# A change to a kernel

A Trainium2 kernel in raw Bass for eight cores. Each change is traced through the code before it is run; then its result is given, and at the end why.

## The inputs

From the reference program:

~~~python
kernel_name = 'mk_recurrent_d1_jaxref_1024_a2216e'
def setup_inputs(seed: int = 0):
    np.random.seed(seed)
    _w = jnp.asarray
    def _L0_attn_setup():
        import jax, jax.numpy as jnp
        import numpy as np
        import math
        from functools import partial
        N_HEAD = 16
        CHUNK = 64
        key = jax.random.key(seed)
        ks = jax.random.split(key, 5)
        B, T, D = (4, 4096, 1024)
        s = 0.02
        return {'x': jax.random.normal(ks[0], (B, T, D), jnp.float32), 'Wq': jax.random.normal(ks[1], (D, D), jnp.float32) * s, 'Wk': jax.random.normal(ks[2], (D, D), jnp.float32) * s, 'Wv': jax.random.normal(ks[3], (D, D), jnp.float32) * s, 'Wo': jax.random.normal(ks[4], (D, D), jnp.float32) * s, 'alpha_raw': jnp.zeros((1, N_HEAD, 1, 1), jnp.float32), 'beta_raw': jnp.zeros((1, N_HEAD, 1, 1), jnp.float32)}
    _L0_attn_in = _L0_attn_setup()
    def _L0_ffn_setup():
        import math
        import jax, jax.numpy as jnp
        import numpy as np
        B, T, D = (4, 4096, 1024)
        H = 16
        HD = D // H
        CAP = int(4096 * 0.125)
        DFF = int(D * 4 * 2 / 3)
        EPS = 1e-06
        def rmsnorm(x, g):
            return x * jax.lax.rsqrt(jnp.mean(x * x, axis=-1, keepdims=True) + EPS) * g
        key = jax.random.key(seed)
        ks = jax.random.split(key, 9)
        s = lambda k, shape: jax.random.normal(k, shape, jnp.float32) * 0.02
        return {'x': jax.random.normal(ks[0], (B, T, D), jnp.float32), 'w_router': s(ks[1], (D,)), 'W_qkv': s(ks[2], (3 * D, D)), 'W_out': s(ks[3], (D, D)), 'g1': jnp.ones((D,), jnp.float32), 'g2': jnp.ones((D,), jnp.float32), 'W1': s(ks[4], (DFF, D)), 'W2': s(ks[5], (DFF, D)), 'W3': s(ks[6], (D, DFF))}
    _L0_ffn_in = _L0_ffn_setup()
    _d = {
        "L0_attn_x": _L0_attn_in["x"],
        "L0_attn_Wq": _L0_attn_in["Wq"],
        "L0_attn_Wk": _L0_attn_in["Wk"],
        "L0_attn_Wv": _L0_attn_in["Wv"],
        "L0_attn_Wo": _L0_attn_in["Wo"],
        "L0_attn_alpha_raw": _L0_attn_in["alpha_raw"],
        "L0_attn_beta_raw": _L0_attn_in["beta_raw"],
        "L0_ffn_w_router": _L0_ffn_in["w_router"],
        "L0_ffn_W_qkv": _L0_ffn_in["W_qkv"],
        "L0_ffn_W_out": _L0_ffn_in["W_out"],
        "L0_ffn_g1": _L0_ffn_in["g1"],
        "L0_ffn_g2": _L0_ffn_in["g2"],
        "L0_ffn_W1": _L0_ffn_in["W1"],
        "L0_ffn_W2": _L0_ffn_in["W2"],
        "L0_ffn_W3": _L0_ffn_in["W3"],
    }
    _x0 = _d["L0_attn_x"]
    _d["L0_attn_x"] = jax.random.normal(jax.random.fold_in(jax.random.key(seed), 1), (16, 2048, 1024), dtype=_x0.dtype)
    del _x0
    return _d
~~~

## The kernel

This version passes the check below. Parts that the changes do not touch are left out, as marked.

~~~python
from contextlib import ExitStack
import numpy as np
import concourse.bass as bass
import concourse.mybir as mybir
from concourse.bass_utils import run_bass_kernel_spmd
from concourse.bass_core_rust import IndirectOffsetOnAxis
F32 = mybir.dt.float32
BF16 = mybir.dt.bfloat16
I32 = mybir.dt.int32
U8 = mybir.dt.uint8
AF = mybir.ActivationFunctionType
ALU = mybir.AluOpType
# ... lines 13 to 15 left out
class Arena:
# ... lines 17 to 20 left out
    def mark(self):
        return self.off
    def reset(self, mark=0):
        self.off = mark
    def al(self, shape, dtype):
        sz = DTSZ[dtype]
        free = 1
        for d in shape[1:]:
            free *= d
        nb = free * sz
        off = (self.off + 127) & ~127
        assert off + nb <= self.nbytes, f"arena overflow: need {nb} at {off}, cap {self.nbytes}"
        self.off = off + nb
        v = self.ap[:, off:off + nb].bitcast(dtype)
        if len(shape) == 3:
            v = v.rearrange("p (a b) -> p a b", a=shape[1])
        elif len(shape) == 4:
            v = v.rearrange("p (a b c) -> p a b c", a=shape[1], b=shape[2])
        if shape[0] < 128:
            v = v[0:shape[0]]
        return v
class Signals:
# ... lines 43 to 48 left out
    def up(self, name, inst, by=1):
        inst.then_inc(self.sem[name], by)
        self.n[name] += by
    def mark(self, label, name):
        self.at[label] = (self.sem[name], self.n[name])
    def of(self, *label):
        return self.at.get(label, (None, 0))
# ... lines 56 to 58 left out
    def _call(self, *args, **kw):
        return self
# ... lines 61 to 69 stand in the diff
}
def build_program(cfg):
    T = cfg["T"]
    R = cfg["R"]
    D = 1024
    H = 16
    DH = 64
    C = 64
    NCH = T // C
    NT = T // 128
    CAP = T // 4
    NCAP = CAP // 128
# ... lines 82 to 89 stand in the diff
    nc = bass.Bass("TRN2", target_bir_lowering=False, detect_race_conditions=True)
    def ext(name, shape, dt=F32):
        return nc.dram_tensor(name, shape, dt, kind="ExternalInput").ap()
    def internal(name, shape, dt=F32):
        return nc.dram_tensor(name, shape, dt, kind="Internal").ap()
    x_in = ext("x", [R, T, D])
# ... lines 96 to 99 left out
    wqkvT_d = ext("wqkvT", [D, 3 * D])
    woutT_d = ext("woutT", [D, D])
    g12_d = ext("g12", [128, 2, D])
    w12_d = ext("w12", [KFF, 128, 8, 256])
    w3T_d = ext("w3T", [DFFP, D])
# ... lines 105 to 112 left out
    y_out = nc.dram_tensor("y", [R, T, D], F32, kind="ExternalOutput").ap()
    xnb_dram = internal("xnb_dram", [R, T, D], BF16)
    idx_dram = [internal(f"idx_dram{i}", [CAP, 1], I32) for i in range(R)]
# ... lines 116 to 122 stand in the diff
    w3b_dram = internal("w3b_dram", [DFFP, D], BF16)
    ctx = ExitStack()
    def sbf(n, s, d=F32):
        return ctx.enter_context(nc.sbuf_tensor(n, s, d))
    with ctx:
# ... lines 128 to 144 left out
        rstd_sb = [sbf(f"rstd_sb{i}", [128, NT]) for i in range(R)]
        nmr_sb = [sbf(f"nmr_sb{i}", [128, NT]) for i in range(R)]
# ... lines 147 to 150 left out
        rki32 = [sbf(f"rki32_{i}", [128, NT], I32) for i in range(R)]
        idx_sb = [sbf(f"idx_sb{i}", [128, NCAP], I32) for i in range(R)]
# ... lines 153 to 161 left out
        ar = Arena(AR[:], ARENA_KB * 1024)
        wk_sb = ar.al([128, 8, D], BF16)
        wv_sb = ar.al([128, 8, D], BF16)
        wq_sb = ar.al([128, 8, D], BF16)
        wo_sb = ar.al([128, 8, D], BF16)
        base = ar.mark()
        xnT = [ar.al([128, 8, 512], BF16) for _ in range(3)]
        qT_sb = [ar.al([128, NP, 512], BF16) for _ in range(2)]
# ... lines 170 to 196 left out
        tie_t = [ar.al([128, 128], BF16) for _ in range(2)]
        ar.reset(beside)
        xe_t = [ar.al([128, D], F32) for _ in range(4)]
# ... lines 200 to 213 stand in the diff
        qkT_sb = ar.al([128, 16, CAP], BF16)
# ... lines 215 to 246 stand in the diff
                    e.wait_ge(s, value)
        def rows(j):
            return slice(j * 128, (j + 1) * 128)
# ... lines 250 to 257 left out
        def over(cols8):
            return cols8.unsqueeze(2).to_broadcast([128, NP, C])
# ... lines 260 to 270 stand in the diff
                return []
            return {25: [(0, 0)], 26: [(0, 1)], 27: [(0, 2)], 28: [(0, 3)], 31: [(1, 0), (1, 1)]}.get(n, [])
        def load(e, name, out, in_, *label):
            sig.up(name, e.dma_start(out=out, in_=in_), 16)
            sig.mark(label, name)
# ... lines 276 to 280 left out
        def load_window(e, r, w):
            for j in range(4 * w, 4 * w + 4):
                e.wait_ge(*of("xnb stored", r, j))
            if w >= 3:
                e.wait_ge(*of("vproj mm", r, WIN * (w - 2) - 1))
            for kt in range(8):
                sig.up(f"w{w}", e.dma_start(out=xnT[w % 3][:, kt, :], in_=xnb_dram[r, cols(w), rows(kt)],
                                            transpose=True), 16)
            sig.mark(("xnT", r, w), f"w{w}")
# ... lines 290 to 292 left out
        def store_selected(e, r, qb):
            e.wait_ge(*of("p h", r, qb))
            load(e, f"xs{qb}", xsel_dram[r, rows(qb), :], x_t[qb][:], "xsel stored", r, qb)
            load(e, f"hs{qb % 2}", hb_dram[r, rows(qb), :], xnb_t[qb % 2][:], "h stored", r, qb)
        def load_index(e, r):
            e.wait_ge(*of("index", r))
# ... lines 299 to 328 stand in the diff
            if r:
# ... lines 330 to 345 stand in the diff
            for o in range(3):
                ff_slab(e, r, o)
            e.wait_ge(*of("f v mm", r, NCAP - 1, 1))
            for a in range(2):
                load(e, "qk1", wA_sb[:, :, cols(a)], wqkv[:, :, a, 1, :], "f wqk", r, 1)
            e.wait_ge(*of("f qk mm", r, 3, 1))
            load(e, "wou", wB_sb[:], woutb_dram.rearrange("(k p) o -> p k o", p=128), "wout", r)
# ... lines 353 to 360 stand in the diff
            load(e, "w32", w3_sb[1][0][:], w3[:, 0:16, cols(1)], "w3", r, 1, 0)
            for o in range(SLABS, KFF):
                ff_slab(e, r, o)
        def sync_program(e):
# ... lines 365 to 380 left out
            e.wait_ge(*of("score", 0, NT - 1))
            for j in range(4):
                load_x(e, 1, j)
            for n in range(NCH):
# ... lines 385 to 393 left out
                if n == 13:
                    load_index(e, 0)
# ... lines 396 to 401 stand in the diff
            for qb in range(NCAP):
                store_selected(e, 1, qb)
# ... lines 404 to 436 stand in the diff
            sig.mark(label, "po")
        def scale_kv(e, r, n):
# ... lines 439 to 451 left out
        def scale_E(e, r, j):
            w = 128 * (j % 4 + 1)
            e.wait_ge(*of("f rec", r, j))
            po_done(e.tensor_tensor(E_sb[j % 4][:, :, 0:w], E_sb[j % 4][:, :, 0:w],
# ... lines 456 to 469 stand in the diff
            sig.up("sc", e.indirect_dma_start(
                out=idx_dram[r], out_offset=IndirectOffsetOnAxis(rki32[r][:, j:j + 1], 0),
                in_=tok_sb[r][:, j:j + 1], in_offset=None, bounds_check=last, oob_is_err=False), 16)
            sig.mark(("index", r), "sc")
        def gather_rows(e, r, last):
            e.wait_ge(*of("idx", r))
            for qb in range(NCAP):
                if r:
                    e.wait_ge(*of("xsel stored", 0, qb))
                else:
                    e.wait_ge(*of("score", 1, NT - NCAP + qb))
                    e.wait_ge(*of("xnb", 1, NT - NCAP + qb))
                sig.up(f"xg{r}", e.indirect_dma_start(
                    out=x_t[qb][:], out_offset=None, in_=x_in.rearrange("r t d -> (r t) d"),
# ... lines 484 to 496 stand in the diff
            last_x = e.alloc_register("last_x")
            e.reg_mov(last_x, R * T - 1)
            for name, w, d in (("wk", wk_sb, wqkvT3_d[1]), ("wv", wv_sb, wqkvT3_d[2]),
                               ("wq", wq_sb, wqkvT3_d[0]), ("wo", wo_sb, woT_d)):
                sig.up(name, e.dma_start(out=w[:], in_=d.rearrange("(k p) o -> p k o", p=128)), 16)
                sig.mark((name,), name)
# ... lines 503 to 513 stand in the diff
                if n == 22:
                    gather_rows(e, 0, last_x)
# ... lines 516 to 518 left out
                if n == 30:
                    gather_rows(e, 1, last_x)
            barrier(e, "gpsimd", "feed forward")
# ... lines 522 to 539 stand in the diff
            sig.mark(label, "ac")
# ... lines 541 to 544 left out
        def inverse_root(e, key, out, tmp, in_, *label):
            e.wait_ge(*of(key, *label))
            ac_done(e.activation(tmp, in_, AF.Ln), key, "ln", *label)
            e.wait_ge(*of(key, "ln", *label))
# ... lines 549 to 552 left out
        def ln_rows(e, r, j):
            c = slice(j, j + 1)
            e.wait_ge(*of("nmr", r, j))
            if j >= 2:
                e.wait_ge(*of("xnb stored", r, j - 2))
            elif r:
                e.wait_ge(*of("xnb stored", 0, NT - 2 + j))
            ac_done(e.activation(xnb_t[j % 2][:], x_t[j % 4][:], AF.Identity, bias=nmr_sb[r][:, c],
                                 scale=rstd_sb[r][:, c]), "xnb", r, j)
# ... lines 562 to 577 left out
        def copy_s(e, r, m, nn):
            if m >= 2:
                e.wait_ge(*of("s stored", r, m - 2))
            ac_copy(e, ("s", r, m, nn), st_sb[m % 2][:, cols(nn)], VB, ("wo mm", r, m, nn))
        def copy_NL(e, r, n, li):
            out = NUL_sb[n % 2][(li + 1) % 2]
            ac_copy(e, ("L", r, n, li), out[:, 2, :, :], blk(L_B), ("L mm", r, n, li))
            if li < 4:
                ac_copy(e, ("N", r, n, li), out[:, 0, :, :], NU_B[:, :, 0, :], ("U mm", r, n, li))
            sig.mark(("NL", r, n, li), "ac")
        def copy_co(e, r, n):
            ac_copy(e, ("co", r, n), coT_sb[(n // 2) % 2][:, :, half(n % 2)], blk(VB), ("out mm", r, n))
        def ac_chunk(e, r, n):
            ahead = n + 1 < NCH
            tiles = ahead_of(n) if r == 0 else ()
# ... lines 593 to 608 stand in the diff
                ac_copy(e, ("Mn", r, n), Mn_sb[:], blk(GB), ("Mn mm", r, n))
            if tiles:
# ... lines 611 to 624 stand in the diff
                inverse_root(e, "p mean", prs_sb[:, qb, 5:6], prs_sb[:, qb, 4:5], prs_sb[:, qb, 3:4], b, qb)
            if r == 0 and n in SPREAD:
                q = SPREAD.index(n)
                if q == 0:
                    e.wait_ge(*of("counts", 0, NT - 1))
# ... lines 630 to 634 left out
            ac_copy(e, ("attnT", r, n), attnT_sb[:], blk(AB), ("attnT mm", r, n))
        def ac_chunks_end(e, r):
            copy_s(e, r, NT - 2, 1)
# ... lines 638 to 650 stand in the diff
                ac_done(e.activation(qkT_sb[:, 8 * a + hp, :], pb[0], AF.Copy, scale=1.0 if a else 0.125),
# ... lines 652 to 654 left out
            for j in range(NF + 3):
                if j < NF:
# ... lines 657 to 660 left out
                    elif r:
                        e.wait_ge(*of("gp stored", r - 1))
                    for i in range(2):
                        ac_done(e.activation(E_sb[j % 4][:, i, 0:w], pbW[1 + j % 2][:, 512 * i:512 * i + w], AF.Exp,
                                             bias=fmax_sb[j % 4][:, i:i + 1], accum_out=fsum_sb[j % 4][:, i:i + 1]),
# ... lines 666 to 671 left out
            for qb in range(NCAP):
# ... lines 673 to 676 left out
                ac_copy(e, ("f2 hT", r, qb), hT_sb[:, :, rows(qb)], tr_bank(qb), ("f2 mm", r, qb))
            for o in range(KFF):
                e.wait_ge(*of("w1 mm", r, o))
# ... lines 680 to 685 stand in the diff
        def scalar_program(e):
# ... lines 687 to 700 left out
            barrier(e, "scalar", "feed forward")
            ac_feed_forward(e, 0)
            ac_feed_forward(e, 1)
            barrier(e, "scalar", "second")
# ... lines 705 to 714 stand in the diff
            sig.mark(label, "dv")
        def statistics(e, bn, mv, ve, x, key, *label):
            for h in range(2):
                dv_done(e.bn_stats(bn[:, h, :], x[:, cols(h)]), key, "bn", *label)
            e.wait_ge(*of(key, "bn", *label))
            dv_done(e.bn_aggr(mv, bn.rearrange("p a b -> p (a b)")), key, "mv", *label)
            e.wait_ge(*of(key, "mv", *label))
# ... lines 722 to 725 left out
        def ln_score(e, r, j):
            if j >= 2:
                e.wait_ge(*of("score", r, j - 2))
            elif r:
                e.wait_ge(*of("score", 0, NT - 1))
# ... lines 731 to 736 left out
        def score_quarter(e, r, q):
# ... lines 738 to 752 left out
            elif r:
                e.wait_ge(*of("spread", 0, T // 512 - 1))
# ... lines 755 to 757 left out
        def count_before(e, r, j):
            mine = sc_sb[r][:, j:j + 1]
            e.wait_ge(*of("sbcast", r, T // 512 - 1))
# ... lines 761 to 774 left out
        def ranks(e, r):
            e.wait_ge(*of("counts", r, NT - 1))
# ... lines 777 to 790 left out
        def select_rows(e, r, qb):
# ... lines 792 to 795 left out
            if qb >= 2:
                e.wait_ge(*of("h stored", r, qb - 2))
            elif r:
                e.wait_ge(*of("h stored", 0, qb + 2))
            else:
                e.wait_ge(*of("xnb stored", 1, NT - 2 + qb))
# ... lines 802 to 814 left out
        def mask_G(e, r, n):
            e.wait_ge(*of("G mm", r, n))
            dv_done(e.tensor_tensor(NUL_sb[n % 2][0][:, 0:3:2, :, :].rearrange("p a h c -> p a (h c)"),
                                    GB.unsqueeze(1).to_broadcast([128, 2, 512]),
# ... lines 819 to 825 stand in the diff
            if li == 1:
                e.wait_ge(*of("ka", r, n))
            if li < 4:
                e.wait_ge(*of("N", r, n, li))
            dv_done(e.tensor_tensor(after, NU_B[:, :, 1, :], before, ALU.add), "U", r, n, li)
# ... lines 831 to 857 left out
        def beside_late(e, n):
# ... lines 859 to 869 left out
            if n == 24:
# ... lines 871 to 901 stand in the diff
                norm_k(e, r, n + 1)
            e.wait_ge(*of("s max", r, n))
# ... lines 904 to 927 stand in the diff
            for qb in range(NCAP):
# ... lines 929 to 953 left out
            for qb in range(NCAP):
                for nn in range(2):
                    e.wait_ge(*of("wout mm", r, qb, nn))
# ... lines 957 to 964 left out
            for o in range(KFF):
                e.wait_ge(*of("w2 mm", r, o))
                e.wait_ge(*of("silu", r, o))
                dv_done(e.tensor_tensor(gT_sb[:, o, :], pb[2 * (o % 2) + 1], su_sb[o % 2][:], ALU.mult), "gT", r, o)
# ... lines 969 to 973 left out
        def vector_program(e):
# ... lines 975 to 995 left out
            barrier(e, "vector", "feed forward")
            dv_feed_forward(e, 0)
            dv_feed_forward(e, 1)
            barrier(e, "vector", "second")
# ... lines 1000 to 1009 stand in the diff
            sig.mark(label, "pe")
        def products(e, out, lhsT, rhs, first, starts=(0,)):
# ... lines 1012 to 1031 left out
        def kproj(e, r, n, part):
            if part == 0:
                e.wait_ge(*of("wk"))
                e.wait_ge(*of("xnT", r, n // WIN))
                if n >= 2 and (n - 2) // WIN + 1 < NCH // WIN:
                    e.wait_ge(*of("q", r, (n - 2) // WIN + 1, (n - 2) % WIN))
# ... lines 1038 to 1040 left out
        def vproj(e, r, n, part):
            if part == 0:
                e.wait_ge(*of("wv"))
# ... lines 1044 to 1047 left out
                pe_done(inst, "vproj mm", r, n)
        def qproj(e, r, w, hp):
# ... lines 1050 to 1059 stand in the diff
            if n >= 2:
                e.wait_ge(*of("Mn", r, n - 1))
# ... lines 1062 to 1065 left out
        def level(e, r, n, li):
            tile = NUL_sb[n % 2][li % 2]
            N, U, L = [tile[:, a, :, :] for a in range(3)]
            e.wait_ge(*of("NL", r, n, li - 1))
            if li < 5:
                pe_done(products(e, blk(L_B), N, L, True), "L mm", r, n, li)
            if li:
                e.wait_ge(*of("U", r, n, li - 1))
            elif n:
                e.wait_ge(*of("U", r, n - 1, LV - 1))
            if li < 4:
                inst = products(e, NU_B, L, tile[:, 0:2, :, :].rearrange("p a h c -> p h a c"), True, (0, 4))
            else:
                inst = products(e, NU_B[:, :, 1, :], L, U, True, (0, 4))
            pe_done(inst, "U mm", r, n, li)
# ... lines 1081 to 1092 left out
        def scores(e, r, n):
            if n:
                e.wait_ge(*of("attnT", r, n - 1))
            e.wait_ge(*of("q", r, n // WIN, NP - 1))
# ... lines 1097 to 1116 left out
        def project_out(e, r, m, nn):
            n = 2 * m + 2 + nn
            e.wait_ge(*of("wo"))
            e.wait_ge(*of("co", r, min(n, NCH) - 1))
# ... lines 1121 to 1132 left out
        def pe_chunks_begin(e, r):
# ... lines 1134 to 1138 left out
                qproj(e, r, 0, hp)
            k_transposed(e, r, 0)
# ... lines 1141 to 1175 stand in the diff
        def pe_chunks_end(e, r):
            outputs(e, r, NCH - 1)
# ... lines 1178 to 1183 left out
        def f_v(e, r):
            e.wait_ge(*of("f hT", r))
            e.wait_ge(*of("f wv", r))
            for qb in range(NCAP):
                for nn in range(2):
# ... lines 1189 to 1191 left out
                    elif r:
                        e.wait_ge(*of("xp", r - 1, 1, max(0, g - 2)))
# ... lines 1194 to 1208 left out
        def f_scores(e, r, j):
# ... lines 1210 to 1214 left out
            else:
                e.wait_ge(*of("f v", r, NCAP - 1, 1))
# ... lines 1217 to 1224 left out
        def f_turn(e, r, j):
# ... lines 1226 to 1228 left out
            elif r:
                e.wait_ge(*of("xp", r - 1, 1, NCAP - 1))
# ... lines 1231 to 1247 left out
        def f_turn_h(e, r, qb):
            e.wait_ge(*of("f2 h", r, qb))
            if qb >= 2:
                e.wait_ge(*of("f2 hT", r, qb - 2))
# ... lines 1252 to 1254 left out
        def pe_feed_forward(e, r):
# ... lines 1256 to 1266 left out
            e.wait_ge(*of("wout", r))
# ... lines 1268 to 1279 left out
            e.wait_ge(*of("f2 hT", r, NCAP - 1))
            for o in range(KFF):
                w = w12_sb[o % SLABS]
                e.wait_ge(*of("w12", r, o))
                if o >= 2:
                    e.wait_ge(*of("silu", r, o - 2))
# ... lines 1286 to 1288 left out
                if o >= 2:
                    e.wait_ge(*of("gT", r, o - 2))
# ... lines 1291 to 1293 left out
            e.wait_ge(*of("gT", r, KFF - 1))
            for nn in range(2):
                for part in range(2):
                    e.wait_ge(*of("w3", r, nn, part))
                for qb in range(NCAP):
                    if nn:
                        e.wait_ge(*of("xp", r, 0, qb))
# ... lines 1301 to 1304 left out
        def tensor_program(e):
# ... lines 1306 to 1308 left out
                spread(e, 0, q, pb[q])
            pe_chunks_begin(e, 0)
# ... lines 1311 to 1320 stand in the diff
            pe_chunks_end(e, 1)
            barrier(e, "tensor", "end")
# ... lines 1323 to 1334 left out
def make_consts(T, CAP):
    import ml_dtypes
    C = 64
# ... lines 1338 to 1351 left out
def make_inputs_map(cfg, xshard, Wq, Wk, Wv, Wo, alpha_raw, beta_raw, w_router,
                    W_qkv, W_out, g1, g2, W1, W2, W3):
    T, R, DFFP = cfg["T"], cfg["R"], cfg["DFFP"]
    CAP = T // 4
    D = 1024
# ... lines 1357 to 1376 left out
_CFG = dict(T=2048, R=2, DFFP=2816)
# ... lines 1378 to 1384 left out
def kernel(L0_attn_x, L0_attn_Wq, L0_attn_Wk, L0_attn_Wv, L0_attn_Wo,
# ... lines 1386 to 1389 left out
    base = make_inputs_map(_CFG, x[0:2], L0_attn_Wq, L0_attn_Wk, L0_attn_Wv,
# ... lines 1391 to 1400 left out
~~~

## The check

Each version is built for the chip and then run in the instruction-level simulator with its race detector on. The run must end, and the outputs must be finite and agree with the reference within bounds. A version can fail by a data race, a semaphore race, a deadlock, NaN or inf, wrong values, a read of memory that it has not written, or a refusal by the build. The simulator fills memory that was never written with NaN and refuses most reads of bytes that still belong to an earlier tile. The race detector takes semaphore waits and drains, with what follows from them, as order. Queue order serves between TensorE's matmuls and transposes, except in the row-tile case below; on another engine it does not order a compute instruction's write after an earlier compute instruction's read, whatever the distance. It also counts as data races, when nothing orders them, two engines on one PSUM bank and 32-partition quadrant, reads included; two matmuls from different row tiles of one tiling mode into one bank and quadrant; and two Pool instructions in which different Q7 cores both read or both write the same 16 partitions, the cores being counted from each operand's start partition. A wait on an engine's compute instruction covers its earlier compute instructions. Most reads of SBUF or PSUM bytes last written under another tensor's name are refused, padding included.

## Change 1, to the kernel above

~~~diff
--- before.py
+++ after.py
@@ -61,9 +61,9 @@
 SEMS = {
     "sync": ["cs", "x0", "x1", "x2", "x3", "xb0", "xb1", "ix0", "ix1", "w0", "w1", "w2", "w3", "st0", "st1",
              "xs0", "xs1", "xs2", "xs3", "hs0", "hs1", "hT", "fwv", "qk0", "qk1", "xsel", "wou", "wf0", "wf1", "wf2", "wf3", "wf4",
-             "w30", "w31", "w32", "w33", "gp", "ex0", "ex1", "ex2", "ex3", "es0", "es1", "es2", "es3",
+             "w30", "w31", "w32", "w33", "ex0", "ex1", "ex2", "ex3", "eg0", "eg1", "eg2", "eg3", "es0", "es1", "es2", "es3",
              "ey0", "ey1", "ey2", "ey3"],
-    "gpsimd": ["po", "sc", "xg0", "xg1", "wk", "wv", "wq", "wo", "pc", "ga0", "ga1", "ga2", "ga3"],
+    "gpsimd": ["po", "sc", "xg0", "xg1", "wk", "wv", "wq", "wo", "pc", "gx0", "gx1", "gs0", "gs1", "gp"],
     "scalar": ["ac"],
     "vector": ["dv"],
     "tensor": ["pe"],
@@ -82,8 +82,7 @@
     DFFP = cfg["DFFP"]
     KFF = DFFP // 128
     NF = 4 * (H // 2)
-    SLABS = 5
-    GROUPS = NCH // 4 + 1
+    SLABS = 3
     NP = H // 2
     LV = 6
     WIN = 8
@@ -116,7 +115,7 @@
     xsel_dram = internal("xsel_dram", [R, CAP, D])
     hb_dram = internal("hb_dram", [R, CAP, D], BF16)
     s_dram = internal("s_dram", [R, T, D], BF16)
-    gp_dram = [internal(f"gp_dram{i}", [CAP, D]) for i in range(R)]
+    g_dram = internal("g_dram", [R, T, D])
     wqkvb_dram = internal("wqkvb_dram", [D, 3 * D], BF16)
     woutb_dram = internal("woutb_dram", [D, D], BF16)
     w12b_dram = internal("w12b_dram", [KFF, 128, 8, 256], BF16)
@@ -200,14 +199,14 @@
         g_t = [ar.al([128, D], F32) for _ in range(4)]
         se_t = [ar.al([128, D], BF16) for _ in range(4)]
         ar.reset(base)
-        xsel_sb = ar.al([128, NCAP, D], F32)
-        mk_z = ar.mark()
-        z_sb = ar.al([128, NCAP, D], F32)
-        mk_h = ar.mark()
         h_sb = ar.al([128, NCAP, D], BF16)
         hT_sb = ar.al([128, 8, CAP], BF16)
         mk_wA = ar.mark()
         wA_sb = ar.al([128, 8, D], BF16)
+        mk_x = ar.mark()
+        xsel_sb = ar.al([128, NCAP, D], F32)
+        mk_z = ar.mark()
+        z_sb = ar.al([128, NCAP, D], F32)
         mk_wB = ar.mark()
         wB_sb = ar.al([128, 8, D], BF16)
         mk_qk = ar.mark()
@@ -215,32 +214,34 @@
         ET_sb = [ar.al([128, 2, NCAP, 128], BF16) for _ in range(3)]
         mk_oT = ar.mark()
         oT_sb = ar.al([128, 8, CAP], BF16)
-        w12_sb = [ar.al([128, 8, 256], BF16) for _ in range(3)]
+        w12_sb = [ar.al([128, 8, 256], BF16) for _ in range(SLABS)]
         ar.reset(mk_z)
         vn_sb = ar.al([128, NCAP, D], BF16)
         E_sb = [ar.al([128, 2, CAP], BF16) for _ in range(4)]
-        ar.reset(mk_h)
-        su_sb = [ar.al([128, CAP], F32) for _ in range(2)]
         ar.reset(mk_qk)
         gT_sb = ar.al([128, KFF, CAP], BF16)
         ar.reset(mk_wA)
         w3a_sb = [ar.al([128, 16, 512], BF16)]
         ar.reset(mk_oT)
         w3a_sb.append(ar.al([128, KFF - 16, 512], BF16))
+        su_sb = [ar.al([128, CAP], F32)]
+        ar.reset(mk_x)
+        w3b_sb = [ar.al([128, 16, 512], BF16)]
         ar.reset(mk_wB)
-        w3b_sb = [ar.al([128, KFF - 16, 512], BF16)]
-        w12_sb += [ar.al([128, 8, 256], BF16) for _ in range(2)]
-        ar.reset(base)
-        w3b_sb.insert(0, ar.al([128, 16, 512], BF16))
+        w3b_sb.append(ar.al([128, KFF - 16, 512], BF16))
+        gate_t = [ar.al([128, D], F32) for _ in range(2)]
+        su_sb.append(ar.al([128, CAP], F32))
         w3_sb = (w3a_sb, w3b_sb)
         pbW = [ctx.enter_context(nc.psum_tensor(f"pbW{i}", [128, 1024], F32)) for i in range(4)]
         pb = [pbW[i // 2][:, (i % 2) * 512:(i % 2) * 512 + 512] for i in range(8)]
         sem = {n: ctx.enter_context(nc.semaphore("s_" + n)) for ns in SEMS.values() for n in ns}
         sig = Signals(sem)
         of = sig.of
-        def barrier(e, who, *key):
+        def passed(who, *key):
             for n in SEMS[who]:
                 sig.mark((*key, n), n)
+        def barrier(e, who, *key):
+            passed(who, *key)
             for n in sem:
                 s, value = of(*key, n)
                 if value > 0:
@@ -260,11 +261,18 @@
         NU_B = pbW[0][:].rearrange("p (h a c) -> p h a c", h=NP, a=2)
         L_B, S_B = pb[2], pb[3]
         KB, VB, GB, AB = pb[4], pb[5], pb[6], pb[7]
+        def q_bank(w, hp):
+            return AB if w == 0 and hp % 2 else KB
         def ahead_of(n):
             return (2 * (n - 8), 2 * (n - 8) + 1) if 8 <= n < 16 else ()
-        def group(k):
-            first = [(0, 2 * k), (0, 2 * k + 1)] if k < NCH // 4 else []
-            return first + ([(1, 2 * k - 2), (1, 2 * k - 1)] if k else [])
+        last_at = [n for n in range(1, NCH) if n % 2 or n <= 4 or n >= 6]
+        last_at.remove(NCH - 3)
+        last_tiles, firsts = [], iter(range(NT))
+        for n in last_at:
+            last_tiles.append((1, (n - 6) // 2) if n >= 6 and n % 2 == 0 else
+                              (1, NT - 3) if n == NCH - 1 else (0, next(firsts)))
+        last_tiles += [(1, NT - 2), (1, NT - 1)]
+        last_at += [NCH, NCH]
         SPREAD = (10, 12, 14, 16)
         def selected_at(r, n):
             if r:
@@ -299,30 +307,31 @@
             sig.up(f"ix{r}", e.dma_start(out=idx_sb[r][:], in_=idx_dram[r].rearrange("(n p) o -> p (n o)", p=128),
                                          allow_slow_non_contiguous=True), 16)
             sig.mark(("idx", r), f"ix{r}")
-        def load_last(e, k):
-            for t, (r, m) in enumerate(group(k)):
-                if k:
-                    store_y(e, k - 1, t) if t == 3 else None
-                    if t < len(group(k - 1)):
-                        e.wait_ge(*of("y", k - 1, t))
-                e.wait_ge(*of("s stored", r, m))
-                load(e, f"ex{t}", xe_t[t][:], x_in[r, rows(m), :], "ex", k, t)
-                load(e, f"es{t}", se_t[t][:], s_dram[r, rows(m), :], "es", k, t)
-        def store_y(e, k, t):
-            if t < len(group(k)):
-                r, m = group(k)[t]
-                e.wait_ge(*of("out", k, t))
-                load(e, f"ey{t}", y_out[r, rows(m), :], xe_t[t][:], "y", k, t)
+        def load_last(e, i):
+            r, m = last_tiles[i]
+            if i >= 4:
+                e.wait_ge(*of("y", i - 4))
+            e.wait_ge(*of("s stored", r, m))
+            load(e, f"ex{i % 4}", xe_t[i % 4][:], x_in[r, rows(m), :], "ex", i)
+            load(e, f"es{i % 4}", se_t[i % 4][:], s_dram[r, rows(m), :], "es", i)
+            load(e, f"eg{i % 4}", g_t[i % 4][:], g_dram[r, rows(m), :], "eg", i)
+        def store_y(e, i):
+            r, m = last_tiles[i]
+            e.wait_ge(*of("out", i))
+            load(e, f"ey{i % 4}", y_out[r, rows(m), :], xe_t[i % 4][:], "y", i)
         def ff_slab(e, r, o):
             if o >= SLABS:
                 e.wait_ge(*of("w2 mm", r, o - SLABS))
             load(e, f"wf{o % SLABS}", w12_sb[o % SLABS][:], w12b_dram[o], "w12", r, o)
-        def ff_begin(e, r):
+        def ff_first(e, r):
             wqkv = wqkvb_dram.rearrange("(k p) (a b c) -> p k a b c", p=128, a=3, b=2)
             e.wait_ge(*of("h stored", r, NCAP - 2))
             e.wait_ge(*of("h stored", r, NCAP - 1))
             if r:
                 e.wait_ge(*of("w2 mm", r - 1, KFF - 1))
+            else:
+                e.wait_ge(*of("out mm", 0, NCH - WIN - 1))
+                e.wait_ge(*of("casts"))
             for kt in range(8):
                 sig.up("hT", e.dma_start(out=hT_sb[:, kt, :], in_=hb_dram[r, :, rows(kt)], transpose=True), 16)
             sig.mark(("f hT", r), "hT")
@@ -330,16 +339,16 @@
                 e.wait_ge(*of("w3 mm", r - 1, 0, NCAP - 1))
             for b in range(2):
                 load(e, "fwv", wA_sb[:, :, cols(b)], wqkv[:, :, 2, b, :], "f wv", r)
+        def ff_begin(e, r):
+            wqkv = wqkvb_dram.rearrange("(k p) (a b c) -> p k a b c", p=128, a=3, b=2)
             if r:
-                for qb in range(NCAP):
-                    store_gp(e, r - 1, qb)
                 e.wait_ge(*of("w3 mm", r - 1, 1, NCAP - 1))
+                for i in range(2):
+                    e.wait_ge(*of("g stored", r - 1, NT - 2 + i))
+                e.wait_ge(*of("gT", r - 1, KFF - 1))
             for a in range(2):
                 load(e, "qk0", wB_sb[:, :, cols(a)], wqkv[:, :, a, 0, :], "f wqk", r, 0)
             load(e, "xsel", xsel_sb[:], xsel_dram[r].rearrange("(n p) d -> p n d", p=128), "f xsel", r)
-        def store_gp(e, r, qb):
-            e.wait_ge(*of("silu p", r, qb))
-            load(e, "gp", gp_dram[r][rows(qb), :], z_sb[:, qb, :], "gp stored", r)
         def ff_rest(e, r):
             wqkv = wqkvb_dram.rearrange("(k p) (a b c) -> p k a b c", p=128, a=3, b=2)
             w3 = w3b_dram.rearrange("(k p) o -> p k o", p=128)
@@ -353,8 +362,6 @@
             e.wait_ge(*of("f qk mm", r, NP - 1, 1))
             load(e, "w30", w3_sb[0][0][:], w3[:, 0:16, cols(0)], "w3", r, 0, 0)
             e.wait_ge(*of("wout mm", r, NCAP - 1, 1))
-            for o in (3, 4):
-                ff_slab(e, r, o)
             load(e, "w31", w3_sb[0][1][:], w3[:, 16:KFF, cols(0)], "w3", r, 0, 1)
             e.wait_ge(*of("z", r, NCAP - 1, 1))
             load(e, "w33", w3_sb[1][1][:], w3[:, 16:KFF, cols(1)], "w3", r, 1, 1)
@@ -396,6 +403,7 @@
                 if 25 <= n < 29:
                     store_selected(e, 0, n - 25)
                 if n == 29:
+                    ff_first(e, 0)
                     load_index(e, 1)
             for m in (NT - 2, NT - 1):
                 store_s(e, 0, m)
@@ -404,33 +412,31 @@
             barrier(e, "sync", "feed forward")
             ff_begin(e, 0)
             ff_rest(e, 0)
+            ff_first(e, 1)
             ff_begin(e, 1)
             ff_rest(e, 1)
-            for qb in range(NCAP):
-                store_gp(e, 1, qb)
+            e.wait_ge(*of("f2 mm", 1, NCAP - 1))
+            load_window(e, 1, 0)
+            e.wait_ge(*of("w2 mm", 1, KFF - 1))
+            load_window(e, 1, 1)
             barrier(e, "sync", "second")
-            load_window(e, 1, 0)
-            load_window(e, 1, 1)
             for n in range(NCH):
                 if n % WIN == 0 and n // WIN + 2 < NCH // WIN:
                     load_window(e, 1, n // WIN + 2)
                 if n >= 4 and n % 2 == 0:
                     store_s(e, 1, (n - 4) // 2)
-                k = n // 4
-                if n % 4 == 2:
-                    load_last(e, k)
-                if k and n % 4 == 0:
-                    store_y(e, k - 1, 0)
-                if k and n % 4 == 1:
-                    store_y(e, k - 1, 1)
-                    store_y(e, k - 1, 2)
+                if n == 0:
+                    load_last(e, 0)
+                for i in range(len(last_tiles)):
+                    if last_at[i] == n + 2:
+                        load_last(e, i)
+                    if last_at[i] == n - 1:
+                        store_y(e, i)
             for m in (NT - 2, NT - 1):
                 store_s(e, 1, m)
-            for t in range(4):
-                store_y(e, GROUPS - 2, t)
-            load_last(e, GROUPS - 1)
-            for t in range(2):
-                store_y(e, GROUPS - 1, t)
+                load_last(e, 2 * NT - 2 + (m + 2 - NT))
+            for i in range(2 * NT - 3, 2 * NT):
+                store_y(e, i)
             barrier(e, "sync", "end")
         def po_done(inst, *label):
             sig.up("po", inst)
@@ -456,14 +462,14 @@
                                     frec_sb[j % 4][:].unsqueeze(2).to_broadcast([128, 2, w]), ALU.mult), "E", r, j)
         def cast_weights(e, piece):
             if piece < 8:
-                out, in_ = wqkvb_dram[rows(piece), :], wqkvT_d[rows(piece), :]
+                out, in_ = [w[rows(piece), :].rearrange("p (a o) -> a p o", a=3) for w in (wqkvb_dram, wqkvT_d)]
             elif piece == 8:
-                out, in_ = woutb_dram, woutT_d
+                out, in_ = [w.rearrange("(a p) o -> p a o", a=8) for w in (woutb_dram, woutT_d)]
             elif piece < 9 + KFF:
-                out, in_ = w12b_dram[piece - 9], w12_d[piece - 9]
+                out, in_ = [w[piece - 9].rearrange("p (a k) c -> a p (k c)", a=2) for w in (w12b_dram, w12_d)]
             else:
                 part = slice(256 * (piece - 9 - KFF), 256 * (piece - 8 - KFF))
-                out, in_ = w3b_dram[part, :], w3T_d[part, :]
+                out, in_ = [w[part, :].rearrange("(a p) o -> p a o", a=2) for w in (w3b_dram, w3T_d)]
             sig.up("pc", e.dma_start(out=out, in_=in_), 16)
         def scatter_tokens(e, r, j, last):
             e.wait_ge(*of("ranks", r))
@@ -484,13 +490,27 @@
                     in_offset=IndirectOffsetOnAxis(idx_sb[r][:, qb:qb + 1], 0),
                     bounds_check=last, oob_is_err=False), 16)
             sig.mark(("xr", r), f"xg{r}")
-        def gather_gate(e, k, t, last):
-            r, m = group(k)[t]
-            e.wait_ge(*of("g", k, t))
-            sig.up(f"ga{t}", e.indirect_dma_start(
-                out=g_t[t][:], out_offset=None, in_=gp_dram[r],
-                in_offset=IndirectOffsetOnAxis(rki32[r][:, m:m + 1], 0), bounds_check=last, oob_is_err=False), 16)
-            sig.mark(("ga", k, t), f"ga{t}")
+        def gate_rows(e, r):
+            e.wait_ge(*of("wout mm", r, NCAP - 1, 1))
+            for j in range(NT + 1):
+                if j < NT:
+                    if j >= 2:
+                        e.wait_ge(*of("g stored", r, j - 2))
+                    sig.up(f"gx{j % 2}", e.dma_start(out=gate_t[j % 2][:], in_=x_in[r, rows(j), :]), 16)
+                    sig.mark(("gx", r, j), f"gx{j % 2}")
+                if j:
+                    e.wait_ge(*of("g", r, j - 1))
+                    sig.up(f"gs{(j - 1) % 2}", e.dma_start(out=g_dram[r, rows(j - 1), :], in_=gate_t[(j - 1) % 2][:]), 16)
+                    sig.mark(("g stored", r, j - 1), f"gs{(j - 1) % 2}")
+        def scatter_gate(e, r, last):
+            for i in range(2):
+                e.wait_ge(*of("g stored", r, NT - 2 + i))
+            for qb in range(NCAP):
+                e.wait_ge(*of("silu p", r, qb))
+                sig.up("gp", e.indirect_dma_start(
+                    out=g_dram.rearrange("r t d -> (r t) d"), out_offset=IndirectOffsetOnAxis(idx_sb[r][:, qb:qb + 1], 0),
+                    in_=z_sb[:, qb, :], in_offset=None, bounds_check=last, oob_is_err=False), 16)
+            sig.mark(("gp stored", r), "gp")
         def gpsimd_program(e):
             last = e.alloc_register("last_selected")
             e.reg_mov(last, CAP - 1)
@@ -503,11 +523,13 @@
             pieces = 9 + KFF + DFFP // 256
             scale_kv(e, 0, 0)
             for n in range(NCH):
-                if n + 1 < NCH:
+                if n + 2 < NCH:
                     scale_kv(e, 0, n + 1)
                 scale_attn(e, 0, n)
-                for piece in range(pieces * n // NCH, pieces * (n + 1) // NCH):
+                for piece in range(min(pieces, 2 * n), min(pieces, 2 * n + 2)):
                     cast_weights(e, piece)
+                if n == 28:
+                    sig.mark(("casts",), "pc")
                 if 8 <= n < 12:
                     for j in range(4 * (n - 8), 4 * (n - 7)):
                         scatter_tokens(e, 0, j, last)
@@ -522,18 +544,14 @@
             for r in range(R):
                 for j in range(NF):
                     scale_E(e, r, j)
+                gate_rows(e, r)
+                scatter_gate(e, r, last_x)
             barrier(e, "gpsimd", "second")
             scale_kv(e, 1, 0)
             for n in range(NCH):
-                k = n // 4
-                if n + 1 < NCH:
+                if n + 2 < NCH:
                     scale_kv(e, 1, n + 1)
                 scale_attn(e, 1, n)
-                if n % 4 == 3:
-                    for t in range(len(group(k))):
-                        gather_gate(e, k, t, last)
-            for t in range(2):
-                gather_gate(e, GROUPS - 1, t, last)
             barrier(e, "gpsimd", "end")
         def ac_done(inst, *label):
             sig.up("ac", inst)
@@ -593,16 +611,19 @@
             before = ahead_of(n - 1) if r == 0 and n else ()
             if n >= 3:
                 copy_s(e, r, (n - 3) // 2, (n - 1) % 2)
-            copy_NL(e, r, n, 0)
+            if ahead:
+                copy_NL(e, r, n, 0)
             if n:
                 ac_copy(e, ("W", r, n - 1), W_sb[:], blk(GB), ("W mm", r, n - 1))
                 copy_co(e, r, n - 1)
             if before:
                 ln_rstd(e, 1, before[1])
-            copy_NL(e, r, n, 1)
+            if ahead:
+                copy_NL(e, r, n, 1)
             if ahead:
                 square_k(e, r, n + 1)
-            copy_NL(e, r, n, 2)
+            if ahead:
+                copy_NL(e, r, n, 2)
             if ahead:
                 invert_norm(e, r, n + 1)
             if n:
@@ -611,14 +632,16 @@
                 ln_rstd(e, 1, tiles[0])
             for b, qb in selected_at(r, n):
                 inverse_root(e, "p var", prs_sb[:, qb, 2:3], prs_sb[:, qb, 1:2], prs_sb[:, qb, 0:1], b, qb)
-            copy_NL(e, r, n, 3)
+            if ahead:
+                copy_NL(e, r, n, 3)
             if ahead:
                 copy_kT(e, r, n + 1)
             e.wait_ge(*of("s sub", r, n))
             ac_done(e.activation(sm_sb[:], sm_sb[:], AF.Exp, scale=0.125), "exp", r, n)
             if ahead:
                 copy_v(e, r, n + 1)
-            copy_NL(e, r, n, 4)
+            if ahead:
+                copy_NL(e, r, n, 4)
             if tiles:
                 ln_rows(e, 1, tiles[0])
             for b, qb in selected_at(r, n):
@@ -638,13 +661,10 @@
             copy_co(e, r, NCH - 1)
             for nn in range(2):
                 copy_s(e, r, NT - 1, nn)
-        def last_gate(e, k):
-            for t, (r, m) in enumerate(group(k)):
-                e.wait_ge(*of("ex", k, t))
-                if k and t < len(group(k - 1)):
-                    e.wait_ge(*of("out", k - 1, t))
-                ac_done(e.activation(g_t[t][:], xe_t[t][:], AF.Silu, bias=nmr_sb[r][:, m:m + 1],
-                                     scale=rstd_sb[r][:, m:m + 1]), "g", k, t)
+        def gate(e, r, j):
+            e.wait_ge(*of("gx", r, j))
+            ac_done(e.activation(gate_t[j % 2][:], gate_t[j % 2][:], AF.Silu, bias=nmr_sb[r][:, j:j + 1],
+                                 scale=rstd_sb[r][:, j:j + 1]), "g", r, j)
         def ac_feed_forward(e, r):
             def copy_qk(hp, a):
                 e.wait_ge(*of("f qk mm", r, hp, a))
@@ -680,6 +700,8 @@
                 if o >= 2:
                     e.wait_ge(*of("gT", r, o - 2))
                 ac_done(e.activation(su_sb[o % 2][:], pb[2 * (o % 2)], AF.Silu), "silu", r, o)
+                if 3 <= o < 3 + NT:
+                    gate(e, r, o - 3)
             for qb in range(NCAP):
                 e.wait_ge(*of("xp", r, 1, qb))
                 ac_done(e.activation(z_sb[:, qb, :], z_sb[:, qb, :], AF.Silu), "silu p", r, qb)
@@ -705,10 +727,7 @@
             ac_chunks_begin(e, 1)
             for n in range(NCH):
                 ac_chunk(e, 1, n)
-                if n % 4 == 3:
-                    last_gate(e, n // 4)
             ac_chunks_end(e, 1)
-            last_gate(e, GROUPS - 1)
             barrier(e, "scalar", "end")
         def dv_done(inst, *label):
             sig.up("dv", inst)
@@ -819,7 +838,7 @@
                                     mNL_sb[:].rearrange("p a h c -> p a (h c)"), ALU.mult), "NL", r, n, -1)
         def copy_q(e, r, w, hp):
             e.wait_ge(*of("q mm", r, w, hp))
-            dv_done(e.tensor_copy(qT_sb[w % 2][:, hp, :], KB), "q", r, w, hp)
+            dv_done(e.tensor_copy(qT_sb[w % 2][:, hp, :], q_bank(w, hp)), "q", r, w, hp)
         def add_U(e, r, n, li):
             before, after = [NUL_sb[n % 2][(li + k) % 2][:, 1, :, :] for k in range(2)]
             e.wait_ge(*of("U mm", r, n, li))
@@ -871,31 +890,32 @@
                 ranks(e, 1)
             for b, qb in selected_at(0, n):
                 select_rows(e, b, qb)
-        def gate_s(e, k, t):
-            e.wait_ge(*of("ga", k, t))
-            e.wait_ge(*of("es", k, t))
-            dv_done(e.tensor_tensor(g_t[t][:], se_t[t][:], g_t[t][:], ALU.mult), "sg", k, t)
-        def add_x(e, k, t):
-            e.wait_ge(*of("sg", k, t))
-            dv_done(e.tensor_tensor(xe_t[t][:], xe_t[t][:], g_t[t][:], ALU.add), "out", k, t)
-        def last_at(n, place):
-            k, t = n // 4 - 1, {(0, "late"): 0, (1, "early"): 1, (1, "late"): 2, (2, "early"): 3}.get((n % 4, place), 4)
-            return [(k, t)] if k >= 0 and t < len(group(k)) else []
+        def gate_s(e, i):
+            e.wait_ge(*of("eg", i))
+            e.wait_ge(*of("es", i))
+            dv_done(e.tensor_tensor(g_t[i % 4][:], se_t[i % 4][:], g_t[i % 4][:], ALU.mult), "sg", i)
+        def add_x(e, i):
+            e.wait_ge(*of("ex", i))
+            e.wait_ge(*of("sg", i))
+            dv_done(e.tensor_tensor(xe_t[i % 4][:], xe_t[i % 4][:], g_t[i % 4][:], ALU.add), "out", i)
         def dv_chunk(e, r, n):
             ahead = n + 1 < NCH
-            add_U(e, r, n, 0)
+            if ahead:
+                add_U(e, r, n, 0)
             if r == 0:
                 beside_early(e, n)
-            for k, t in last_at(n, "early") if r else ():
-                gate_s(e, k, t)
-                add_x(e, k, t)
-            add_U(e, r, n, 1)
+            last = [i for i in range(2 * NT) if r and last_at[i] == n]
+            for i in last if n < NCH - 1 else ():
+                gate_s(e, i)
+            if ahead:
+                add_U(e, r, n, 1)
             if n:
                 e.wait_ge(*of("state mm", r, n - 1))
                 dv_done(e.tensor_copy(Mt_sb[:], blk(S_B)), "Mt", r, n)
             if ahead:
                 sum_k(e, r, n + 1)
-            add_U(e, r, n, 2)
+            if ahead:
+                add_U(e, r, n, 2)
             e.wait_ge(*of("S mm", r, n))
             dv_done(e.tensor_reduce(smax_sb[:], blk(AB), axis=AX.X, op=ALU.max), "s max", r, n)
             if ahead:
@@ -904,24 +924,28 @@
             if n:
                 e.wait_ge(*of("attn", r, n - 1))
             dv_done(e.tensor_tensor(sm_sb[:], blk(AB), over(smax_sb[:]), ALU.subtract), "s sub", r, n)
-            add_U(e, r, n, 3)
+            if ahead:
+                add_U(e, r, n, 3)
             if r == 0:
                 beside_middle(e, n)
-            add_U(e, r, n, 4)
+            if ahead:
+                add_U(e, r, n, 4)
             e.wait_ge(*of("exp", r, n))
             dv_done(e.tensor_reduce(ssum_sb[:], sm_sb[:], axis=AX.X, op=ALU.add), "s sum", r, n)
             e.wait_ge(*of("s sum", r, n))
             dv_done(e.reciprocal(srec_sb[:], ssum_sb[:]), "s rec", r, n)
-            if ahead:
+            if n + 2 < NCH:
                 mask_G(e, r, n + 1)
-            add_U(e, r, n, 5)
+            if ahead:
+                add_U(e, r, n, 5)
             if n // WIN + 1 < NCH // WIN:
                 copy_q(e, r, n // WIN + 1, n % WIN)
             if r == 0:
                 beside_late(e, n)
-            for k, t in last_at(n, "late") if r else ():
-                gate_s(e, k, t)
-                add_x(e, k, t)
+            for i in last:
+                if n == NCH - 1:
+                    gate_s(e, i)
+                add_x(e, i)
         def dv_feed_forward(e, r):
             if r:
                 e.wait_ge(*of("gp stored", r - 1))
@@ -1000,10 +1024,9 @@
             dv_chunks_begin(e, 1)
             for n in range(NCH):
                 dv_chunk(e, 1, n)
-            for k in (GROUPS - 2, GROUPS - 1):
-                for t in range(len(group(k))):
-                    gate_s(e, k, t)
-                    add_x(e, k, t)
+            for i in (2 * NT - 2, 2 * NT - 1):
+                gate_s(e, i)
+                add_x(e, i)
             barrier(e, "vector", "end")
         def pe_done(inst, *label):
             sig.up("pe", inst)
@@ -1050,10 +1073,10 @@
             e.wait_ge(*of("wq"))
             e.wait_ge(*of("xnT", r, w))
             e.wait_ge(*of("kn", r, max(0, (w - 1) * WIN + hp + 1)))
-            if w == 0 and hp:
-                e.wait_ge(*of("q", r, w, hp - 1))
+            if w == 0 and hp >= 2:
+                e.wait_ge(*of("q", r, w, hp - 2))
             for kt in range(8):
-                inst = e.matmul(KB, wq_sb[:, kt, rows(hp)], xnT[w % 3][:, kt, :], start=kt == 0, stop=kt == 7)
+                inst = e.matmul(q_bank(w, hp), wq_sb[:, kt, rows(hp)], xnT[w % 3][:, kt, :], start=kt == 0, stop=kt == 7)
             pe_done(inst, "q mm", r, w, hp)
         def k_transposed(e, r, n):
             e.wait_ge(*of("kn", r, n))
@@ -1141,35 +1164,41 @@
             gram(e, r, 0)
         def pe_chunk(e, r, n):
             ahead = n + 1 < NCH
-            level(e, r, n, 0)
+            if ahead:
+                level(e, r, n, 0)
             if n:
                 forget(e, r, n - 1)
                 outputs(e, r, n - 1)
             if ahead:
                 kproj(e, r, n + 1, 0)
-            level(e, r, n, 1)
+            if ahead:
+                level(e, r, n, 1)
             if ahead:
                 kproj(e, r, n + 1, 1)
             if n:
                 state(e, r, n - 1)
-            level(e, r, n, 2)
+            if ahead:
+                level(e, r, n, 2)
             scores(e, r, n)
             if n:
                 state_transposed(e, r, n)
             if ahead:
                 vproj(e, r, n + 1, 0)
-            level(e, r, n, 3)
+            if ahead:
+                level(e, r, n, 3)
             if ahead:
                 k_transposed(e, r, n + 1)
                 vproj(e, r, n + 1, 1)
-            level(e, r, n, 4)
+            if ahead:
+                level(e, r, n, 4)
             if r == 0 and n in SPREAD:
                 spread(e, 1, SPREAD.index(n), AB)
-            if ahead:
+            if n + 2 < NCH:
                 gram(e, r, n + 1)
             if n // WIN + 1 < NCH // WIN:
                 qproj(e, r, n // WIN + 1, n % WIN)
-            level(e, r, n, 5)
+            if ahead:
+                level(e, r, n, 5)
             if n >= 2:
                 project_out(e, r, (n - 2) // 2, n % 2)
             attn_transposed(e, r, n)
@@ -1311,10 +1340,12 @@
             for n in range(NCH):
                 pe_chunk(e, 0, n)
             pe_chunks_end(e, 0)
-            barrier(e, "tensor", "feed forward")
+            passed("tensor", "feed forward")
+            e.wait_ge(*of("s", 0, NT - 1, 1))
             pe_feed_forward(e, 0)
             pe_feed_forward(e, 1)
-            barrier(e, "tensor", "second")
+            passed("tensor", "second")
+            e.wait_ge(*of("xp", 1, 1, NCAP - 1))
             pe_chunks_begin(e, 1)
             for n in range(NCH):
                 pe_chunk(e, 1, n)
~~~

### Trace

1. The hunks, in order.
 - SEMS: `gp` moves to gpsimd; `eg0..3`, `gx0/1` and `gs0/1` are new; `ga*` goes.
 - `SLABS` 5→3; `GROUPS` removed; `g_dram [R,T,D]` replaces `gp_dram`.
 - Arena reordered: h, hT, wA, xsel, z, wB, qk. New `gate_t`; `su_sb` and w3b moved.
 - `passed` split from `barrier`; `q_bank` alternates KB/AB; `last_at`/`last_tiles` replace groups.
 - `load_last`, `store_y` and the sync loop go per tile; `ff_first` is split off and moved to n == 29.
 - `cast_weights` views are reshaped. `gate_rows` and `scatter_gate` are new on gpsimd; `gate` is new on scalar.
 - `level`, `copy_NL` and `add_U` skip the last chunk; `gram`, `mask_G` and `scale_kv` skip n + 1 = NCH − 1.
 - Two PE barriers become `passed` plus one wait.

2. Arena, in KiB from `base`, with T = 2048, NCAP = 4, KFF = 22.
 - h 0–8, hT 8–16, wA 16–32, xsel 32–48, z 48–64, wB 64–80, qkT 80–96, ET 96–102, oT 102–110, w12 110–122.
 - Overlays: vn and E 48–64, gT 80–102, w3a 16–32 and 102–108, su[0] 108–110, w3b 32–48 and 64–70, gate_t 70–78, su[1] 78–80.
 - Each overlay ends inside its host buffer.

3. `ff_first(e, 0)` at n = 29 writes hT (xnT[1]) and wA (xnT[2], qT[0]) during the chunks. Is window 2 still in use there? The wait on `of("out mm", 0, NCH - WIN - 1)` is out mm of chunk 23. On PE, vproj of 23 (pe_chunk 22) and the scores of 23 come earlier. Window 3 uses xnT[0] and qT[1], at 0–8 and 32–40, which are not written. The bf16 weights are ready through `e.wait_ge(*of("casts"))`: 9 + 22 + 11 = 42 pieces, two per chunk, all issued by n = 20 and marked at 28.

4. `load_window(e, 1, 0)` and `(e, 1, 1)` now precede the "second" barrier. They overwrite h_sb (8 KiB) and hT_sb (8 KiB). The waits are `f2 mm` 1, 3 for h and `w2 mm` 1, 21 for hT. The PE matmuls of w1 precede w2 in issue, and matmuls complete in program order by the Trainium skill's TensorE page. Both overwrites are ordered.

5. `passed("tensor", "second")` with the wait on `xp` 1, 1, 3: are ScalarE reads of PSUM covered? DV `gT` waits `silu`, so the last xp follows every silu read. For "feed forward", `s` 0, 15, 1 follows wo mm, co and out mm of chunk 31, hence the softmax reads of AB. DV beside-work that might read PSUM late sits in left-out lines; the printed lines show none.

6. `q_bank`: in window 0, hp 0, 2, 4, 6 go to KB and 1, 3, 5, 7 to AB. The wait on `q` hp − 2 protects the same bank. `scores` waits `q` at NP − 1 = 7 before writing AB. For kproj 1 into KB, level 0 waits NL; its DV mask appears to follow the copies, but the body of `dv_chunks_begin` is left out.

7. `gate_rows`: gate_t lies on wB, and the first load waits `wout mm` r, 3, 1. Trips: j = 0 and 1 load freely; j = 2 waits `g stored` 0; j = 15 waits 13; the extra trip j = 16 only stores row 15. ScalarE runs `gate` for o = 3..18, below 22. Each gx or gs increment is issued after the previous wait on that semaphore was met. `ff_begin(e, 1)` waits both last `g stored` and `gT` 0, 21 before reloading wB, which frees gate_t and su[1].

8. `scatter_gate` overwrites rows of g_dram by `idx_sb`, the same indices and bound `last_x` that `gather_rows` uses on `x_in`, so they run over (r t). It first waits both parity stores, which cover all 16. Before gate_rows(1) can store, wout mm 1 must occur, and that follows DV's wait on `gp stored` 0. The second write of z into g_dram is therefore ordered.

9. SLABS = 3: for r = 1, slabs 0..2 take no wait inside `ff_slab`, but `ff_first(e, 1)` waited `w2 mm` 0, 21 earlier on the same sequencer. The cast views keep a contiguous last dimension and equal shapes on both sides.

10. The last stage. `last_at` starts from n = 1..31, since every n is odd, at most 4, or at least 6. Removing 29 leaves 30 entries, and two of value 32 are appended. So last_at[0] = 1, last_at[27] = 28, last_at[28] = 30, last_at[29] = 31, last_at[30] = last_at[31] = 32. Tiles: r = 0 gets 16 (n = 2, 4 and the odd n to 27). r = 1 gets 13 from n = 6..30, one at 31, then (1,14) and (1,15). The total is 32.

11. Sync loop by hand.
 - n = 0: load 0, load 1.
 - n = 2: load 3 (last_at 4), store 0.
 - n = 14: load 15, which waits y 11, stored at n = 13. The store of i = 12 is placed before that load by the order of i.
 - n = 28: store_s m = 12, load 28 for tile (1,12), store y 26. That load's s row was issued just before.
 - n = 29: load 29 for tile (1,13), store y 27. Is s row 13 stored by then? `store_s(e, 1, (n - 4) // 2)` gives 13 only at n = 30. In the i loop, `last_at[i] == n + 2` with n = 29 is 31, so i = 29, tile (1, NT − 3) = (1,13). Its `load_last` waits `of("s stored", r, m)` with m = 13.

12. What does that wait mean? store_s is called on sync only, for m = 13 at n = 30 and for 14 and 15 after the loop. The label must hold its final semaphore value beforehand, because sync's program already waits on labels such as `out` that vector marks later; `_call` returning self fits a counting pass. The lines that build it are left out, but forward labels are needed throughout. At n = 29, then, sync waits for a store that sync issues one trip later.

13. Could another engine issue that store? Printed calls of `store_s` appear only in `sync_program`. The wait before the loads sits on the sequencer, so nothing after it is issued. Sync would never reach n = 30.

14. The same pattern recurs at n = 30: last_at 32 == n + 2 selects i = 30 and 31, whose s rows 14 and 15 are stored only after the loop, where both loads are called a second time. Even if step 11's case were passed, this would block too.

15. Effects: `ex`, `es` and `eg` 29 never arrive. Vector's `gate_s` for i = 29 at n = 31 waits for ever, and all "end" barriers hang.

16. Ranking: the sync self-wait at n = 29 is certain on every schedule. No race or illegal operand was found before it in the printed lines; the left-out parts of steps 5 and 6 remain a small doubt. The forecast is a deadlock.

Verdict before the run: it deadlocks (chance of passing: 3 in 100).

### Result

The version deadlocked.

~~~text
DeadlockException: Deadlock detected!
simulate(): machine quiescent with 5 timeline(s) still parked — deadlock:
  Core 0: SP waits for an instruction of its own.
  Core 0: SP is stuck at I-793 (EventSemaphore, just before kernel.py:282): s_st1 (Sem114) is 224 and must be >= 240. SP I-798 (DMACopy, kernel.py:282) would add 16, but comes 5 instructions after this wait, on the same engine; 1 more instruction would add to it.
  Core 0: PL is stuck at I-10131 (EventSemaphore): s_st0 (Sem113) is 240 and must be >= 256. SP I-812 (DMACopy, kernel.py:282) would add 16, but comes 19 instructions after I-793, where SP is stuck.
  Core 0: DVE is stuck at I-5207 (EventSemaphore, just before kernel.py:896): s_eg1 (Sem141) is 112 and must be >= 128. SP I-796 (DMACopy, kernel.py:282) would add 16, but comes 3 instructions after I-793, where SP is stuck.
  Core 0: PE is stuck at I-39826 (EventSemaphore, just before kernel.py:1149): s_ac (Sem166) is 1685 and must be >= 1686. ACT I-8997 (Activation, kernel.py:562) would add 1, but comes 2 instructions after I-8995, where ACT is stuck; 1 more instruction would add to it.
  Core 0: ACT is stuck at I-8995 (EventSemaphore, just before kernel.py:562): s_st1 (Sem114) is 224 and must be >= 240. SP I-798 (DMACopy, kernel.py:282) would add 16, but comes 5 instructions after I-793, where SP is stuck; 1 more instruction would add to it.
~~~

## Trying a fix

Steps 11 to 14 found it: SP I-793 needs s_st1 at 240, the store of row tile 13, but SP's own I-798 supplies it; 224 ends at tile 11. Entry 29 must load after that store, and entries 30 and 31 only after the loop.

~~~diff
--- before.py
+++ after.py
@@ -429,5 +429,5 @@
                     load_last(e, 0)
                 for i in range(len(last_tiles)):
-                    if last_at[i] == n + 2:
+                    if (i < 2 * NT - 3 and last_at[i] == n + 2) or (i, n) == (2 * NT - 3, NCH - 2):
                         load_last(e, i)
                     if last_at[i] == n - 1:
~~~

Entry 29 loads at n = 30 behind store_s of 13, whose two halves are copied by chunk 30, while vector needs it only late in chunk 31. Entries 30 and 31 load once, behind their stores; their slots are freed by y 26 and y 27, stored at n = 28 and 29. Each entry is loaded and stored once. The remaining risk is a race or wrong value that the deadlock hid, chiefly around the gate scatter and left-out lines. Chance of passing: 82 in 100.

The patched version passed the check.

The run confirms the cause and the patch as one edit: entries 29, 30 and 31 were not tried apart, and the patched version was not run on a chip. It cures the fault, as each of the three loads now stands behind the store it reads, with no wait added. It gives up a trip of lead for entry 29, loaded one trip before its use.

## Why change 1 failed

The rule, from the code and the message: a queue cannot pass a wait that only its own later entry satisfies. A chip would hang too; the Trainium skill's page on hangs names unsatisfiable semaphore waits. Before change 1, group 7, which holds (1, 13), loaded at n = 30 after that trip's `store_s`, and the last group after the final stores.

The trace in hindsight. The forecast of a deadlock was right. Steps 11 to 13 decided it.

Step 15 is false in "all "end" barriers hang": DVE stops at `s_eg1`, ACT waits for `s_st1` before an activation, and PE waits for `s_ac`, so those three, like SP, never reach that barrier. Only PL's wait, `s_st0` at 256, is likely the barrier.

Step 12's counting pass was a guess over left-out lines; the wait for 240 confirms that the final value was known. Step 14's second fault, loads 30 and 31 at n = 30, is real by the code but was never reached in a run; the patched version excludes it. Steps 5 and 6 rested partly on left-out lines; the patched version's pass shows no fault there.

To carry over. When loads are moved earlier in a queue that also issues the stores they wait for, tabulate for the last trips the trip of each load against the trip of its store, including items that the loop and its tail both issue.
